# A change to a kernel

A Trainium2 kernel in raw Bass. Each change is traced through the code before it is run; then its result is given, and at the end why.

## The inputs

From the reference program:

~~~python
kernel_name = 'mk_adaln_d1_jaxref_r4_dd7f69'
_drawn_inputs = setup_inputs
def setup_inputs(seed: int=0):
    np.random.seed(seed)
    _w = jnp.asarray
    def _L0_attn_setup():
        import jax, jax.numpy as jnp
        import numpy as np
        BH = 32
        BW = 32
        key = jax.random.key(seed)
        k1, k2, k3, k4 = jax.random.split(key, 4)
        B, S, K, N = (2, 512, 1024, 1024)
        data = jax.random.normal(k1, (B, S, K), dtype=jnp.float32)
        weight = jax.random.normal(k2, (N, K), dtype=jnp.float32) * 0.02
        bias = jax.random.normal(k3, (N,), dtype=jnp.float32) * 0.02
        Nb, Kb = (N // BH, K // BW)
        block_on = jax.random.uniform(k4, (Nb, Kb)) < 0.3
        mask = jnp.repeat(jnp.repeat(block_on, BH, axis=0), BW, axis=1).astype(jnp.int32)
        return {'data': data, 'mask': mask, 'weight': weight, 'bias': bias}
    _L0_attn_in = _L0_attn_setup()
    def _L0_ffn_setup():
        import jax, jax.numpy as jnp
        import numpy as np
        D_MODEL = 1024
        D_FF = 2752
        def _dequant_matmul(x, w_int, s):
            w = w_int.astype(jnp.float32) * s
            return x @ w.T
        key = jax.random.key(seed)
        ks = jax.random.split(key, 7)
        x = jax.random.normal(ks[0], (4, 512, D_MODEL), dtype=jnp.float32)
        gate_w = jax.random.randint(ks[1], (D_FF, D_MODEL), -128, 128, dtype=jnp.int32)
        up_w = jax.random.randint(ks[2], (D_FF, D_MODEL), -128, 128, dtype=jnp.int32)
        down_w = jax.random.randint(ks[3], (D_MODEL, D_FF), -128, 128, dtype=jnp.int32)
        gate_s = jax.random.uniform(ks[4], (D_FF, 1), dtype=jnp.float32) * 0.01
        up_s = jax.random.uniform(ks[5], (D_FF, 1), dtype=jnp.float32) * 0.01
        down_s = jax.random.uniform(ks[6], (D_MODEL, 1), dtype=jnp.float32) * 0.01
        return {'x': x, 'gate_w': gate_w, 'gate_s': gate_s, 'up_w': up_w, 'up_s': up_s, 'down_w': down_w, 'down_s': down_s}
    _L0_ffn_in = _L0_ffn_setup()
    _L0_c = _w((lambda *s: np.random.randn(*s).astype(np.float32) * 0.05)(1, 1024))
    _L0_wmod = _w((lambda *s: np.random.randn(*s).astype(np.float32) * 0.05)(1024, 6 * 1024) * 1024 ** (-0.5))
    _d = {'L0_attn_data': _L0_attn_in['data'], 'L0_attn_mask': _L0_attn_in['mask'], 'L0_attn_weight': _L0_attn_in['weight'], 'L0_attn_bias': _L0_attn_in['bias'], 'L0_ffn_gate_w': _L0_ffn_in['gate_w'], 'L0_ffn_gate_s': _L0_ffn_in['gate_s'], 'L0_ffn_up_w': _L0_ffn_in['up_w'], 'L0_ffn_up_s': _L0_ffn_in['up_s'], 'L0_ffn_down_w': _L0_ffn_in['down_w'], 'L0_ffn_down_s': _L0_ffn_in['down_s'], 'L0_c': _L0_c, 'L0_wmod': _L0_wmod}
    _x0 = _d['L0_attn_data']
    _d['L0_attn_data'] = jax.random.normal(jax.random.fold_in(jax.random.key(seed), 1), (1, 2048, 1024), dtype=_x0.dtype)
    del _x0
    return _d
def setup_inputs(seed=0):
    import zlib
    import numpy as np
    out = dict(_drawn_inputs(seed))
    spreads = {}
    factors = {'L0_attn_bias': 7.937}
    for name, (base, spread) in spreads.items():
        noise = np.random.default_rng([zlib.crc32(name.encode()), seed]).standard_normal(out[name].shape)
        drawn = base * np.exp(spread * noise) if base else spread * noise
        out[name] = jnp.asarray(drawn.astype(out[name].dtype))
    for name, factor in factors.items():
        out[name] = (out[name] * factor).astype(out[name].dtype)
    return out
~~~

## The kernel

This version passes the check below. Parts that the changes do not touch are left out, as marked.

~~~python
from contextlib import ExitStack
import concourse.bass as bass
from concourse import mybir
F32 = mybir.dt.float32
F16 = mybir.dt.float16
I32 = mybir.dt.int32
ALU = mybir.AluOpType
ACT = mybir.ActivationFunctionType
AXX = mybir.AxisListType.X
P = 128
EPS = 1e-5
GATE_FLOOR = 0.25
def adaln_kernel(nc, data, mask, weight, bias, gate_w, gate_s, up_w, up_s, down_w, down_s, c_in, wmod, out):
    T, D = data.shape[1], data.shape[2]
    F = gate_w.shape[0]
    Q = 32
    A = P // Q
    KT = D // P
    KA = D // A
    NT = T // P
    H = 512
    FT = F // P
    FL = F - FT * P
    FA = FT * Q
    NF = FT + 1
    assert FL == P // 2 and NF % 2 == 0 and D == 2 * H and KA == KT * Q
    BT = H // P
    NB = T // H
    NQ = 4
    QB = D // Q // NQ
    FC = 3
    CF = FT // FC
    LO = 2048.0
    W_MAX = 128.0
    x_v = data.rearrange("o (n p) d -> (o n) p d", p=P)
    out_v = out.rearrange("o (n p) d -> (o n) p d", p=P)
    x1_d = nc.dram_tensor("x1_scratch", (NT, P, D), F32).ap()
    h_d = nc.dram_tensor("h_scratch", (NT, P, 2 * D), F16).ap()
    h_blk = h_d.rearrange("(b t) p e -> b p t e", t=BT)
    w_v = weight.rearrange("(q b j) (a k) -> q a j b k", q=NQ, j=Q, a=A)
    m_v = mask.rearrange("(q b j) (a k) -> q a j b k", q=NQ, j=Q, a=A)
# ... lines 42 to 46 left out
    with ExitStack() as ctx:
        ctx.enter_context(nc.allow_non_contiguous_dma(reason="the scales of the weights, once, 22 KB"))
        def sem(name):
            return ctx.enter_context(nc.semaphore(name))
        wgu = ctx.enter_context(nc.sbuf_tensor("wgu", [P, FT * 2 * D + D], F16))
        wgu_u = wgu[:, :].rearrange("p (u e) -> p u e", e=D)
        gbs = ctx.enter_context(nc.sbuf_tensor("gbs", [P, D], F32))
        small = ctx.enter_context(nc.sbuf_tensor("small", [P, 304], F32))
        WORK = nc.sbuf_bytes_remaining // 64 * 64
        work = ctx.enter_context(nc.sbuf_tensor("work", [P, WORK // 4], F32))
        top = [0, 0]
        def carve(phase, nbytes, dt=F32):
            o = top[phase]
            top[phase] = o + nbytes
            assert top[phase] <= WORK, (phase, top[phase], WORK)
            v = work[:, o // 4:(o + nbytes) // 4]
            return v if dt == F32 else v.bitcast(dt)
# ... lines 64 to 74 left out
        NS = 3
# ... lines 76 to 85 left out
        DC = A * CF * Q
# ... lines 87 to 89 left out
        wst = [pre[:, 2048 * k:2048 * (k + 1)] for k in range(2)]
        mst = [pre[:, 4096 + 2048 * k:4096 + 2048 * (k + 1)].bitcast(I32) for k in range(2)]
        NM = 3
        PIECE = KT * H
        mp = [pre[:, 8192 + PIECE * k:8192 + PIECE * (k + 1)] for k in range(NM)]
# ... lines 95 to 102 left out
        def cols(n):
            used[0] += n
            assert used[0] <= 304
            return small[:, used[0] - n:used[0]]
        cvec = cols(KT)
        csil = cols(KT)
        colm = cols(4 * KT)
        sgs = cols(NF)
        sus = cols(NF)
        msum = [cols(QB * KT) for _ in range(2)]
        bnst = [cols(12) for _ in range(2)]
        mv = [cols(2) for _ in range(2)]
        ve = [cols(1) for _ in range(2)]
        rstd = [cols(1) for _ in range(2)]
        mhalf = cols(1)
        eps = cols(1)
        one = cols(1)
        two = cols(1)
        bmx = cols(4)
        bma = cols(4)
        sc = cols(10)
        spare = cols(5)
        pA = ctx.enter_context(nc.psum_tensor("pA", [P, 4, H], F32))
        pB = ctx.enter_context(nc.psum_tensor("pB", [P, 4, H], F32))
        z1T, z2T = pB[:, 0:2, :], pB[:, 2:4, :]
        colp = pB[:, 2, 0:2 * KT]
        colp2 = pA[:, 3, 0:2 * KT]
        sump = pB[:, 3, 0:QB * KT]
        rowp = [pB[:, 2:4, :].rearrange("p h n -> p (h n)"),
                pB[:, 0:2, :].rearrange("p h n -> p (h n)")]
        consts_set = sem("consts_set")
        c_loaded = sem("c_loaded")
        silu_c_done = sem("silu_c_done")
        scales_loaded = sem("scales_loaded")
        bias_loaded = sem("bias_loaded")
        ds_loaded = sem("ds_loaded")
        piece_loaded = [sem(f"piece_loaded{k}") for k in range(NM)]
        dve_summed = sem("dve_summed")
        pool_summed = sem("pool_summed")
        piece_scaled = sem("piece_scaled")
        acc_used = sem("acc_used")
        cols2_copied = sem("cols2_copied")
        wm_loaded = [sem(f"wm_loaded{k}") for k in range(2)]
        mask_summed = sem("mask_summed")
        mask_total = sem("mask_total")
        mask_bits = sem("mask_bits")
        w_masked = sem("w_masked")
        w_turned = sem("w_turned")
        cols1_ready = sem("cols1_ready")
        cols2_ready = sem("cols2_ready")
        ga_ready = sem("ga_ready")
        gb_ready = sem("gb_ready")
        bounds_in = sem("bounds_in")
        bounds_out = sem("bounds_out")
        dve_step = sem("dve_step")
# ... lines 158 to 168 left out
        pair_free = sem("pair_free")
# ... lines 170 to 182 left out
        gu_done = sem("gu_done")
        silu_done = sem("silu_done")
        h2_done = sem("h2_done")
        h2hi_done = sem("h2hi_done")
        down_done = sem("down_done")
        down_read = sem("down_read")
        tmp_ready = sem("tmp_ready")
        scaled = sem("scaled")
        res_ready = sem("res_ready")
        x1_loaded = [sem(f"x1_loaded{k}") for k in range(4)]
        res_stored = [sem(f"res_stored{k}") for k in range(4)]
        PIECE_COUNT = [16 * (m // NM + 1) for m in range(12)]
        DVE_SUMMED = {0: 2, 1: 4, 2: 6, 3: 8, 4: 9, 5: 10, 6: 12, 8: 14, 10: 15}
        POOL_SUMMED = {7: 2, 9: 4, 11: 5}
        UNIT_INC = 16 * A
        ND = FC * (D // P) + 1
        primed = (h2_done, res_ready, dn_turned, dn_cast, down_read)
        PRIMED = 1
        NCONST = 12
        block = ctx.enter_context(nc.Block())
        class Tile:
            def __init__(self, j, o):
                self.j, self.o = j, o
                self.n, self.half, self.par = 2 * j + o, j + o // 2, o % 2
            def __add__(self, d):
                return Tile(self.j, self.o + d)
        LAST = NT - 1
        FIRST_LOOPED, PAIRS = 5, (NT - 8) // 2
        def static(t, lo, hi):
            return not isinstance(t.n, int) or lo <= t.n <= hi
        def each_tile(eng, step, first=0):
            for i in range(first, FIRST_LOOPED):
                step(Tile(0, i))
            with eng.Fori(0, PAIRS) as j:
                step(Tile(j, FIRST_LOOPED))
                step(Tile(j, FIRST_LOOPED + 1))
            for i in range(FIRST_LOOPED + 2 * PAIRS, NT + 1):
                step(Tile(0, i))
        def units(t):
            if static(t, 2, LAST):
                for s in range(NS):
                    r = NS * (t.o - 2) + s
                    yield s, 2 * NS * t.j + r, NS * t.j + r // 2, r % 2
            if not static(t, 0, LAST - 1) and static(t, 0, LAST):
                yield 0, NS * (NT - 2), FT, 0
        NU = 2 * FT + 1
        assert NS * (NT - 2) == 2 * FT
        def trailing(t):
            return {0: [], 1: [], 2: [], 3: [Tile(0, 0), Tile(0, 1)]}.get(t.n if isinstance(t.n, int) else None, [t + (-2)])
        def halves_of(v, h, src):
            if v in (2, 5):
                return [(acc[v][:, h * H:(h + 1) * H], src)]
            by_tile = acc[v].rearrange("p (c a i) -> p a c i", c=KT, a=A)
            return [(by_tile[:, 2 * h + k], src[:, k * KA:(k + 1) * KA].rearrange("p (c i) -> p c i", c=KT))
                    for k in range(A // 2)]
        def wait_summed(eng, m):
            if m in DVE_SUMMED:
                eng.wait_ge(dve_summed, DVE_SUMMED[m])
            else:
                eng.wait_ge(pool_summed, POOL_SUMMED[m])
        @block.sync
        def _(sp):
            def load_x(t):
                sp.dma_start(xt[t.par], x_v[t.n]).then_inc(x_loaded[t.par], 16)
            def load_piece(m):
                if m >= NM:
                    wait_summed(sp, m - NM)
                dst = mp[m % NM].rearrange("p (t n) -> p t n", t=KT)
                sp.dma_start(dst, mod_v[:, :, m * H:(m + 1) * H]).then_inc(piece_loaded[m % NM], 16)
            def load_units(t):
                for s, u, c, g in units(t):
                    if static(t, 3, NT):
                        sp.wait_ge(unit_turned, u - NS + 1)
                    dst = stg[s].rearrange("p (b k) -> p b k", b=A)
                    for a in range(A):
                        rows = slice(Q * a, Q * (a + 1))
                        if isinstance(c, int) and c == FT:
                            for gg in range(2):
                                sp.dma_start(dst[rows, 2 * gg:2 * gg + 2], gu_l[gg][a]).then_inc(unit_loaded[s], 16)
                        else:
                            sp.dma_start(dst[rows], gu_v[g][c, a]).then_inc(unit_loaded[s], 16)
            def load_quarter(q):
                if q >= 2:
                    sp.wait_ge(w_turned, q - 1)
                for a in range(A):
                    rows = slice(Q * a, Q * (a + 1))
                    sp.dma_start(mst[q % 2].rearrange("p (b k) -> p b k", b=QB)[rows], m_v[q, a])\
                      .then_inc(wm_loaded[q % 2], 16)
                    sp.dma_start(wst[q % 2].rearrange("p (b k) -> p b k", b=QB)[rows], w_v[q, a])\
                      .then_inc(wm_loaded[q % 2], 16)
            load_x(Tile(0, 0))
            load_piece(0)
            load_piece(1)
            load_x(Tile(0, 1))
            load_piece(2)
            load_piece(3)
            for q in range(NQ):
                load_quarter(q)
            load_piece(4)
            load_piece(5)
            for i in range(2):
                sp.wait_ge(x_copied, i + 1)
                sp.wait_ge(z_done[0], i + 1)
                load_x(Tile(0, i + 2))
            for m in range(6, 10):
                load_piece(m)
            def step(t):
                if static(t, 1, LAST - 3):
                    sp.wait_ge(z_done[0], t.n + 2)
                    sp.wait_ge(xg_ready, t.n + 2)
                    load_x(t + 3)
                if static(t, 1, LAST - 1):
                    load_units(t + 1)
                if isinstance(t.n, int) and t.n == 1:
                    load_piece(10)
                    load_piece(11)
            each_tile(sp, step, 1)
            sp.wait_ge(t_done[0], NT)
            sp.dma_start(ds, down_s.rearrange("n o -> o n").to_broadcast([P, D])).then_inc(ds_loaded, 16)
            def load_h(b):
                sp.dma_start(hT_in, h_blk[b].rearrange("p t e -> p t e")).then_inc(ht_loaded, 16)
# ... lines 304 to 309 left out
            def load_dn(v, dq, fq):
                sp.wait_ge(dn_turned, v + PRIMED)
                for a in range(A):
                    dst = dstg[Q * a:Q * (a + 1), 0:DC].rearrange("p (b k) -> p b k", b=A)
                    sp.dma_start(dst, dn_v[dq, fq, a]).then_inc(dn_loaded, 16)
# ... lines 315 to 322 left out
            G = 2 * BT
            def load_x1(b, g):
                if not isinstance(b, int) or b or g >= 4:
                    sp.wait_ge(res_stored[g % 4], 32 * b + 16 * (g // 4))
                sp.dma_start(io[g % 4], x1_d[BT * b + g // 2, :, (g % 2) * H:(g % 2 + 1) * H])\
                  .then_inc(x1_loaded[g % 4], 16)
            def store_block(b, last):
                for k in range(2):
                    sp.wait_ge(x1_stored[k], 16 * NT // 2)
# ... lines 332 to 351 left out
        def _(pool):
# ... lines 353 to 369 left out
            def link(*ins):
                for i in ins:
                    i.then_inc(pool_step, 1)
                steps[0] += len(ins)
                pool.wait_ge(pool_step, steps[0])
            def rstd_of(L, n):
                pool.wait_ge(mv_done[L], n + 1)
                pool.tensor_tensor(ve[L], mv[L][:, 1:2], eps, ALU.add).then_inc(ve_done[L], 1)
                pool.wait_ge(ve_done[L], n + 1)
                pool.tensor_tensor(rstd[L], ve[L], mhalf, ALU.pow).then_inc(rstd_done[L], 1)
            def add_bias(t):
                pool.wait_ge(x_loaded[t.par], 16 * t.half + 16)
                pool.tensor_tensor(xg[t.par], xt[t.par], gab, ALU.add).then_inc(xg_ready, 1)
            rstd_of(0, 0)
            pool.tensor_copy(xg[0], xt[0]).then_inc(x_copied, 1)
            rstd_of(0, 1)
            pool.tensor_copy(xg[1], xt[1]).then_inc(x_copied, 1)
            for q in range(NQ):
                pool.wait_ge(mask_bits, q + 1)
                w = wst[q % 2].rearrange("p (b i) -> p b i", i=Q)
                bits = msum[q % 2].rearrange("p (b o) -> p b o", o=1).to_broadcast([P, QB * KT, Q])
                pool.tensor_tensor(w, w, bits, ALU.mult).then_inc(w_masked, 1)
            def sum_right(v):
                pool.wait_ge(piece_scaled, v - 2)
                if v < 5:
                    pool.wait_ge(acc_used, v - 1)
                w = mp[(2 * v + 1) % NM].rearrange("p (t n) -> p t n", t=KT)
                n = KT // 2
                while n > 1:
                    link(pool.tensor_tensor(w[:, 0:n], w[:, 0:n], w[:, n:2 * n], ALU.add))
                    n //= 2
                for (dst, a), (_, b) in zip(halves_of(v, 1, w[:, 0]), halves_of(v, 1, w[:, 1])):
                    pool.tensor_tensor(dst, a, b, ALU.add).then_inc(pool_summed, 1)
            def lo_part(r):
                pool.wait_ge(hi_ready, r.n + 1)
                pool.tensor_tensor(hs[r.par][:, 1, :], hf, hs[r.par][:, 0, :], ALU.subtract).then_inc(lo_ready, 1)
                pool.wait_ge(lo_ready, r.n + 1)
                pool.dma_start(h_d[r.n], hs[r.par].rearrange("p s e -> p (s e)")).then_inc(h_stored[r.par], 16)
            def step(t):
                tile = t.n if isinstance(t.n, int) else None
                if tile == 3:
                    pool.wait_ge(bounds_in, 4)
                    pool.partition_all_reduce(bma, bmx, P, bass.bass_isa.ReduceOp.max).then_inc(bounds_out, 1)
                if static(t, 0, LAST - 2):
                    rstd_of(0, t.n + 2)
                if tile == 0:
                    pool.wait_ge(ga_ready, 1)
                    pool.wait_ge(x_copied, 2)
                    for i in range(2):
                        pool.tensor_tensor(xg[i], xg[i], gab, ALU.add).then_inc(xg_ready, 1)
                for r in trailing(t):
                    lo_part(r)
                if static(t, 0, LAST):
                    rstd_of(1, t.n)
                    pool.wait_ge(x1_ready, t.n + 1)
                if static(t, 0, LAST - 2):
                    add_bias(t + 2)
                if static(t, 0, LAST):
                    pool.dma_start(x1_d[t.n], x1[t.par]).then_inc(x1_stored[t.par], 16)
                if tile in (0, 1, 3):
                    sum_right({0: 3, 1: 4, 3: 5}[tile])
            each_tile(pool, step)
            lo_part(Tile(0, LAST))
            def finish(q, k, loaded):
                pool.wait_ge(down_read, q + 1 + PRIMED)
                pool.tensor_tensor(tmp, tmp, gbs[:, (k % 2) * H:(k % 2 + 1) * H], ALU.mult).then_inc(scaled, 1)
                pool.wait_ge(scaled, q + 1)
                pool.wait_ge(x1_loaded[k], loaded)
                pool.tensor_tensor(io[k], tmp, io[k], ALU.add).then_inc(res_ready, 1)
            pool.wait_ge(gb_ready, 1)
            with pool.Fori(0, 2 * NB) as r:
                for k in range(4):
                    finish(4 * r + k, k, 16 * r + 16)
        @block.scalar
        def _(act):
            act.wait_ge(consts_set, NCONST)
            act.dma_start(cvec, c_in.rearrange("o (p t) -> (o p) t", p=P)).then_inc(c_loaded, 16)
            act.wait_ge(c_loaded, 16)
            act.activation(csil, cvec, ACT.Silu).then_inc(silu_c_done, 1)
            wait_summed(act, 0)
            act.dma_start(gab, bias.rearrange("(o n) -> o n", o=1).to_broadcast([P, D])).then_inc(bias_loaded, 16)
            for s_in, s_col, r in ((gate_s, sgs, 0), (up_s, sus, P // 2)):
                for a in range(A):
                    src = s_in[FA * a:FA * (a + 1), :].rearrange("(c i) o -> i (c o)", i=Q)
                    act.dma_start(s_col[Q * a:Q * (a + 1), 0:FT], src).then_inc(scales_loaded, 16)
                act.dma_start(s_col[r:r + FL, FT:NF], s_in[FT * P:F, :]).then_inc(scales_loaded, 16)
            act.wait_ge(acc_used, 2)
            act.activation(colm[:, 0:KT], colp[:, 0:KT], ACT.Copy).then_inc(cols1_ready, 1)
            act.activation(colm[:, KT:2 * KT], colp[:, KT:2 * KT], ACT.Copy, bias=1.0).then_inc(cols1_ready, 1)
            act.wait_ge(cols1_ready, 2)
            def shift_scale(dst, src, L):
                for c in range(KT):
                    last = act.activation(dst[:, c, :], src[:, c, :], ACT.Identity,
                                          scale=colm[:, (2 * L + 1) * KT + c:(2 * L + 1) * KT + c + 1],
                                          bias=colm[:, 2 * L * KT + c:2 * L * KT + c + 1])
                return last
            z1T_c = z1T.rearrange("p h (c t) -> p (h c) t", t=P)
            z2T_c = z2T.rearrange("p h (c t) -> p (h c) t", t=P)
            hf_c = hf.rearrange("p (c t) -> p c t", c=KT)
            def turn_out(t):
                act.wait_ge(t_done[0], t.n + 1)
                if static(t, 2, NT):
                    act.wait_ge(attn_done, t.n - 1)
                shift_scale(hT1[t.par], z1T_c, 0).then_inc(hT1_ready, 1)
            turn_out(Tile(0, 0))
            def second_input(r):
                act.wait_ge(t_done[1], r.n + 1)
                if static(r, 1, NT):
                    act.wait_ge(lo_ready, r.n)
                shift_scale(hf_c, z2T_c, 1).then_inc(hf_ready, 1)
                act.wait_ge(hf_ready, r.n + 1)
                if static(r, 2, NT):
                    act.wait_ge(h_stored[r.par], 16 * r.half)
                act.activation(hs[r.par][:, 0, :], hf, ACT.Copy).then_inc(hi_ready, 1)
            def scale_right(v):
                m = 2 * v + 1
                act.wait_ge(piece_loaded[m % NM], PIECE_COUNT[m])
                w = mp[m % NM].rearrange("p (t n) -> p t n", t=KT)
                for t in range(KT):
                    last = act.activation(w[:, t], w[:, t], ACT.Copy, scale=csil[:, t:t + 1])
                last.then_inc(piece_scaled, 1)
            def step(t):
                tile = t.n if isinstance(t.n, int) else None
                if static(t, 0, LAST - 1):
                    turn_out(t + 1)
                if tile in (1, 2):
                    scale_right(tile + 2)
                if tile == 2:
                    act.wait_ge(w_turned, NQ)
                if tile == 3:
                    act.wait_ge(cols2_ready, 2)
                    second_input(Tile(0, 0))
                for s, u, c, g in units(t):
                    act.wait_ge(unit_turned, u + 1)
                    act.activation(wgu_u[:, 2 * c + g, :], trn[s], ACT.Copy).then_inc(unit_cast, 1)
                for r in trailing(t):
                    if tile != 3 or r.n:
                        second_input(r)
                if tile == 3:
                    scale_right(5)
                if tile == FIRST_LOOPED - 1:
                    wait_summed(act, 10)
                    wait_summed(act, 11)
            each_tile(act, step)
            def tile_out(n, c, k):
                act.wait_ge(gu_done, n + 1)
                act.wait_ge(h2_done, n + PRIMED)
                act.activation(silu, pA[:, 2 * k, :], ACT.Silu, scale=sgs[:, bass.ds(c, 1)]).then_inc(silu_done, 1)
                act.wait_ge(h2_done, n + 1 + PRIMED)
                act.activation(h2[:, 0, c, :], pA[:, 2 * k + 1, :], ACT.Copy, scale=1.0 / LO).then_inc(h2hi_done, 1)
            def last_tile_out(n):
                k, lo_h, up_h = 2 * ((NF - 1) % 2), slice(0, FL), slice(FL, P)
                act.wait_ge(gu_done, n + 1)
                act.wait_ge(h2_done, n + PRIMED)
                act.activation(silu[up_h], pA[lo_h, k, :], ACT.Silu, scale=sgs[lo_h, FT:NF]).then_inc(silu_done, 1)
                act.wait_ge(h2_done, n + 1 + PRIMED)
                act.activation(h2[lo_h, 0, FT, :], pA[up_h, k, :], ACT.Copy, scale=1.0 / LO)
                act.activation(h2[up_h, 0, FT, :], pA[up_h, k, :], ACT.Copy, scale=1.0 / LO).then_inc(h2hi_done, 1)
            def dn_out(v, dq, fq):
                act.wait_ge(dn_turned, v + 1 + PRIMED)
                dst = wd[:, CF * fq:CF * (fq + 1), bass.ds(P * dq, P)]
                act.activation(dst, dtrn[:, 0:DC].rearrange("p (c d) -> p c d", c=CF), ACT.Copy).then_inc(dn_cast, 1)
            def last_dn_out():
                act.wait_ge(dn_turned, ND + PRIMED)
                act.activation(wd[0:FL, FT, :], dtrn[0:FL, :], ACT.Copy)
                act.activation(wd[FL:P, FT, :], dtrn[FL:P, :], ACT.Copy, scale=1.0 / LO).then_inc(dn_cast, 1)
            def out_half(q, k):
                act.wait_ge(down_done, q + 1)
                act.wait_ge(res_ready, q + PRIMED)
                act.activation(tmp, pB[:, 2 * k, :], ACT.Copy).then_inc(tmp_ready, 1)
            def down_out(b):
                with act.Fori(0, BT) as ts:
                    for k in range(2):
                        out_half(2 * BT * b + 2 * ts + k, k)
# ... lines 544 to 569 left out
        def _(pe):
            def transpose(L, t):
                z, dst, taken = ((z1, z1T, hT1_ready), (z2, z2T, hf_ready))[L]
                zc = z.rearrange("p (c k) -> p c k", c=KT)
                pe.wait_ge(z_done[L], t.n + 1)
                if static(t, 1, NT):
                    pe.wait_ge(taken, t.n)
                for c in range(KT):
                    last = pe.transpose(dst[:, c // 4, (c % 4) * P:(c % 4 + 1) * P], zc[:, c], ident)
                last.then_inc(t_done[L], 1)
            def attend(t, h):
                if h == 0:
                    pe.wait_ge(hT1_ready, t.n + 1)
                    if static(t, 2, NT):
                        pe.wait_ge(pair_free, t.n - 1)
                for c in range(KT):
                    last = pe.matmul(pA[:, 2 * t.par + h, :], hT1[t.par][:, c, :], wT[:, c, h * H:(h + 1) * H],
                                     start=(c == 0), stop=(c == KT - 1))
                if h == 1:
                    last.then_inc(attn_done, 1)
            def columns(v, dst):
                for h in range(2):
                    wait_summed(pe, 2 * v + h)
                for c in range(KT):
                    last = pe.matmul(dst[:, c:c + 1], acc[v][:, P * c:P * (c + 1)], one, start=True, stop=True)
                last.then_inc(acc_used, 1)
            def gate_row(v, dst):
                for h in range(2):
                    wait_summed(pe, 2 * v + h)
                for h in range(2):
                    last = pe.matmul(dst[:, h * H:(h + 1) * H], two.to_broadcast([P, P]), acc[v][:, h * H:(h + 1) * H],
                                     start=True, stop=True)
                last.then_inc(acc_used, 1)
            def mask_total_of(q):
                pe.wait_ge(mask_summed, q + 1)
                pe.matmul(sump, blk1, msum[q % 2], start=True, stop=True).then_inc(mask_total, 1)
            pe.wait_ge(consts_set, NCONST)
            transpose(0, Tile(0, 0))
            for v in range(2):
                columns(v, colp[:, KT * v:KT * (v + 1)])
            mask_total_of(0)
            transpose(0, Tile(0, 1))
            mask_total_of(1)
            mask_total_of(2)
            pe.wait_ge(w_turned, NQ // 2)
            attend(Tile(0, 0), 0)
            mask_total_of(3)
            attend(Tile(0, 1), 0)
            pe.wait_ge(w_turned, NQ)
            attend(Tile(0, 0), 1)
            gate_row(2, rowp[0])
            transpose(0, Tile(0, 2))
            attend(Tile(0, 1), 1)
            def step(t):
                tile = t.n if isinstance(t.n, int) else None
                if static(t, 0, LAST):
                    attend(t, 0)
                if tile == 3:
                    for v in (3, 4):
                        columns(v, colp2[:, KT * (v - 3):KT * (v - 2)])
                if static(t, 0, LAST - 1):
                    transpose(0, t + 1)
                if tile == LAST:
                    gate_row(5, rowp[1])
                if tile != 3:
                    transpose(1, t + (-2))
                if tile == 3:
                    pe.wait_ge(cols2_copied, 1)
                if static(t, 0, LAST):
                    attend(t, 1)
                if tile == 3:
                    transpose(1, Tile(0, 1))
            each_tile(pe, step, 2)
            def gate_up(b, n, c, k):
                pe.wait_ge(ht_loaded, 16 * b + 16)
                pe.wait_ge(pair_free, NT + n - 1)
                for g in range(2):
                    for kc in range(KT):
                        for s in range(2):
                            last = pe.matmul(pA[:, 2 * k + g, :], wgu_u[:, 2 * c + g, P * kc:P * (kc + 1)], hT[:, s, kc],
                                             start=(kc == 0 and s == 0), stop=(kc == KT - 1 and s == 1))
                last.then_inc(gu_done, 1)
            def last_gate_up(n):
                pe.wait_ge(pair_free, NT + n - 1)
                for kc in range(KT):
                    for s in range(2):
                        last = pe.matmul(pA[:, 2 * ((NF - 1) % 2), :], wgu_u[:, 2 * FT, P * kc:P * (kc + 1)], hT[:, s, kc],
                                         start=(kc == 0 and s == 0), stop=(kc == KT - 1 and s == 1))
                last.then_inc(gu_done, 1)
            def down(b, ts, k):
                q = 2 * BT * b + 2 * ts + k
                pe.wait_ge(pair_free, NT + NF * b + FT)
                for c in range(FT):
                    for s in range(2):
                        pe.matmul(pB[:, 2 * k + s, :], h2[:, s, c, bass.ds(P * ts, P)], wd[:, c, k * H:(k + 1) * H],
                                  start=(c == 0), stop=(c == FT - 1 and s == 1))
                pe.wait_ge(pair_free, NT + NF * b + NF)
                pe.matmul(pB[:, 2 * k, :], h2[:, 0, FT, bass.ds(P * ts, P)], wd[:, FT, k * H:(k + 1) * H],
                          start=False, stop=True).then_inc(down_done, 1)
                pe.wait_ge(down_read, q + PRIMED)
# ... lines 670 to 690 left out
        def _(dve):
            steps = [0]
            def link(*ins):
                for i in ins:
                    i.then_inc(dve_step, 1)
                steps[0] += len(ins)
                dve.wait_ge(dve_step, steps[0])
            def stats(L, n, src):
                for h in range(2):
                    dve.bn_stats(bnst[L][:, 6 * h:6 * h + 6], src[:, h * H:(h + 1) * H])
                dve.drain()
                dve.bn_aggr(mv[L], bnst[L]).then_inc(mv_done[L], 1)
            def normalise(L, t):
                z, src = ((z1, xt[t.par]), (z2, x1[t.par]))[L]
                dve.wait_ge(rstd_done[L], t.n + 1)
                if static(t, 1, NT):
                    dve.wait_ge(t_done[L], t.n)
                dve.tensor_scalar(z.rearrange("p (c a i) -> p a c i", c=KT, a=A),
                                  src.rearrange("p (a c i) -> p a c i", c=KT, a=A),
                                  mv[L][:, 0:1], rstd[L], ALU.subtract, ALU.mult).then_inc(z_done[L], 1)
            def norm1(t):
                dve.wait_ge(x_loaded[t.par], 16 * t.half + 16)
                stats(0, t.n, xt[t.par])
                normalise(0, t)
            def residual(t):
                dve.wait_ge(attn_done, t.n + 1)
                if static(t, 2, NT):
                    dve.wait_ge(x1_stored[t.par], 16 * t.half)
                ps = pA[:, 2 * t.par:2 * t.par + 2, :].rearrange("p h n -> p (h n)")
                dve.tensor_tensor(x1[t.par], ps, ga, ALU.mult).then_inc(pair_free, 1)
                dve.wait_ge(pair_free, t.n + 1)
                dve.wait_ge(xg_ready, t.n + 1)
                dve.tensor_tensor(x1[t.par], x1[t.par], xg[t.par], ALU.add).then_inc(x1_ready, 1)
                dve.wait_ge(x1_ready, t.n + 1)
                stats(1, t.n, x1[t.par])
            def turn_units(t):
                for s, u, c, g in units(t):
                    dve.wait_ge(unit_loaded[s], UNIT_INC * (t.n - 1) if not (isinstance(c, int) and c == FT)
                                else UNIT_INC * (NT - 2) + 2 * UNIT_INC)
                    if static(t, 3, NT):
                        dve.wait_ge(unit_cast, u - NS + 1)
                    dve.transpose(trn[s].rearrange("p (c b i) -> p c b i", c=KT, b=A),
                                  stg[s].rearrange("p (b c i) -> p c b i", b=A, c=KT)).then_inc(unit_turned, 1)
            def clamp_gate(dst, tmp_row, src):
                link(dve.tensor_scalar(tmp_row, src, 0.0, -0.5, ALU.is_ge, ALU.add))
                link(dve.tensor_scalar(dst.bitcast(I32), src.bitcast(I32), 0x7FFFFFFF, None, ALU.bitwise_and))
                link(dve.scalar_tensor_tensor(out=dst, in0=dst, scalar=2 * GATE_FLOOR, in1=tmp_row,
                                              op0=ALU.max, op1=ALU.mult))
            def sum_half(v, h):
                m = 2 * v + h
                dve.wait_ge(piece_loaded[m % NM], PIECE_COUNT[m])
                if v in (2, 3, 4):
                    dve.wait_ge(acc_used, v - 1)
                w = mp[m % NM].rearrange("p (t n) -> p t n", t=KT)
                link(*[dve.tensor_scalar(dst, src, csil[:, 0:1], None, ALU.mult) for dst, src in halves_of(v, h, w[:, 0])])
                for t in range(1, KT):
                    sums = [dve.scalar_tensor_tensor(out=dst, in0=src, scalar=csil[:, t:t + 1], in1=dst,
                                                     op0=ALU.mult, op1=ALU.add) for dst, src in halves_of(v, h, w[:, t])]
                    if t < KT - 1:
                        link(*sums)
                for i in sums:
                    i.then_inc(dve_summed, 1)
            def mask_sums(q):
                dve.wait_ge(wm_loaded[q % 2], 2 * A * 16 * (q // 2 + 1))
                dve.tensor_reduce(msum[q % 2], mst[q % 2].rearrange("p (b i) -> p b i", i=Q), AXX, ALU.add)\
                   .then_inc(mask_summed, 1)
            dve.wait_ge(consts_set, NCONST)
            norm1(Tile(0, 0))
            norm1(Tile(0, 1))
            dve.wait_ge(silu_c_done, 1)
            for m in range(4):
                sum_half(m // 2, m % 2)
            mask_sums(0)
            for q in range(NQ):
                dve.wait_ge(mask_total, q + 1)
                dve.tensor_scalar(msum[q % 2], sump, 0.0, None, ALU.is_gt).then_inc(mask_bits, 1)
                if q + 1 < NQ:
                    mask_sums(q + 1)
                dve.wait_ge(w_masked, q + 1)
                dve.transpose(wT[:, :, QB * Q * q:QB * Q * (q + 1)].rearrange("p c (b i) -> p c b i", i=Q),
                              wst[q % 2].rearrange("p (b c i) -> p c b i", b=QB, c=KT)).then_inc(w_turned, 1)
            for h in range(2):
                sum_half(2, h)
            def gate_a():
                dve.wait_ge(acc_used, 3)
                clamp_gate(ga, x1[1], rowp[0])
                dve.wait_ge(bias_loaded, 16)
                dve.tensor_tensor(gab, gab, ga, ALU.mult).then_inc(ga_ready, 1)
                dve.wait_ge(ga_ready, 1)
            def scales():
# ... lines 781 to 783 left out
                link(dve.tensor_copy(s_b, colp2[:, 0:KT]))
                dve.tensor_scalar(one_cb, colp2[:, KT:2 * KT], 1.0, None, ALU.add).then_inc(cols2_copied, 1)
                dve.wait_ge(cols2_copied, 1)
                for k, v in enumerate((one_cb, s_b, sgs, sus)):
# ... lines 788 to 793 left out
                def power(bound, p, s, inv):
                    link(dve.tensor_scalar(bound, bound, 2.0 ** -60, 2.0 ** 60, ALU.max, ALU.min))
                    link(dve.tensor_scalar(p.bitcast(I32), bound.bitcast(I32), 0x7F800000, None, ALU.bitwise_and))
                    link(dve.tensor_scalar(s.bitcast(I32), p.bitcast(I32), -1.0, float((2 * 127 + 14) << 23),
                                           ALU.mult, ALU.add))
                    link(dve.tensor_scalar(inv, p, 2.0 ** -14, None, ALU.mult))
# ... lines 800 to 807 left out
                link(dve.tensor_scalar(sus, sus, i1, s2, ALU.mult, ALU.mult))
                dve.tensor_scalar(one_cb, one_cb, s1, None, ALU.mult).then_inc(cols2_ready, 1)
                dve.tensor_scalar(s_b, s_b, s1, None, ALU.mult).then_inc(cols2_ready, 1)
            def gate_b():
                dve.wait_ge(acc_used, 6)
                clamp_gate(gbs[:, :], sgn, rowp[1])
                dve.wait_ge(ds_loaded, 16)
                dve.scalar_tensor_tensor(out=gbs[:, :], in0=gbs[:, :], scalar=sc[:, 9:10], in1=ds,
                                         op0=ALU.mult, op1=ALU.mult).then_inc(gb_ready, 1)
            def step(t):
                tile = t.n if isinstance(t.n, int) else None
                late_units = tile in (2, 3)
                if tile == 3:
                    scales()
                if not late_units:
                    turn_units(t)
                if static(t, 0, LAST - 2):
                    norm1(t + 2)
                if tile == 0:
                    gate_a()
                if static(t, 1, NT):
                    normalise(1, t + (-1))
                if static(t, 0, LAST):
                    residual(t)
                if late_units:
                    turn_units(t)
                if tile in (0, 1, 3):
                    sum_half({0: 3, 1: 4, 3: 5}[tile], 0)
            each_tile(dve, step)
            gate_b()
            def tile_out(n, c, k):
                dve.wait_ge(silu_done, n + 1)
                up = pA[:, 2 * k + 1, :]
                dve.scalar_tensor_tensor(out=up, in0=up, scalar=sus[:, bass.ds(c, 1)], in1=silu, op0=ALU.mult, op1=ALU.mult)\
                   .then_inc(h2_done, 1)
                dve.wait_ge(h2_done, n + 1 + PRIMED)
                dve.wait_ge(h2hi_done, n + 1)
                dve.scalar_tensor_tensor(out=h2[:, 1, c, :], in0=h2[:, 0, c, :], scalar=-LO, in1=up,
                                         op0=ALU.mult, op1=ALU.add).then_inc(pair_free, 1)
            def last_tile_out(n):
                up_h = slice(FL, P)
                dve.wait_ge(silu_done, n + 1)
                up = pA[up_h, 2 * ((NF - 1) % 2), :]
                dve.scalar_tensor_tensor(out=up, in0=up, scalar=sus[up_h, FT:NF], in1=silu[up_h], op0=ALU.mult,
                                         op1=ALU.mult).then_inc(h2_done, 1)
                dve.wait_ge(h2_done, n + 1 + PRIMED)
                dve.wait_ge(h2hi_done, n + 1)
                dve.scalar_tensor_tensor(out=h2[up_h, 0, FT, :], in0=h2[up_h, 0, FT, :], scalar=-LO, in1=up,
                                         op0=ALU.mult, op1=ALU.add).then_inc(pair_free, 1)
            def turn_dn(v):
                dve.wait_ge(dn_loaded, A * 16 * (v + 1))
                dve.wait_ge(dn_cast, v + PRIMED)
                dve.transpose(dtrn[:, 0:DC].rearrange("p (c b i) -> p c b i", c=CF, b=A),
                              dstg[:, 0:DC].rearrange("p (b c i) -> p c b i", b=A, c=CF)).then_inc(dn_turned, 1)
            def down_out(b):
                with dve.Fori(0, BT) as ts:
                    for k in range(2):
                        dve.wait_ge(tmp_ready, 2 * BT * b + 2 * ts + k + 1)
                        dve.scalar_tensor_tensor(out=tmp, in0=pB[:, 2 * k + 1, :], scalar=1.0 / LO, in1=tmp,
                                                 op0=ALU.mult, op1=ALU.add).then_inc(down_read, 1)
            tile_out(0, 0, 0)
            tile_out(1, 1, 1)
# ... lines 870 to 889 left out
_INS = ['L0_attn_data', 'L0_attn_mask', 'L0_attn_weight', 'L0_attn_bias', 'L0_ffn_gate_w', 'L0_ffn_gate_s',
        'L0_ffn_up_w', 'L0_ffn_up_s', 'L0_ffn_down_w', 'L0_ffn_down_s', 'L0_c', 'L0_wmod']
def kernel(**inputs):
# ... lines 893 to 897 left out
    for name in _INS:
        a = np.ascontiguousarray(inputs[name])
        arrays[f"in_{name}"] = a
        args.append(nc.dram_tensor(f"in_{name}", a.shape, mybir.dt.from_np(a.dtype), kind="ExternalInput").ap())
    shape = np.asarray(inputs['L0_attn_data']).shape
    out = nc.dram_tensor("out_0", shape, F32, kind="ExternalOutput").ap()
# ... lines 904 to 907 left out
~~~

## The check

Each version is built for the chip and then run in the instruction-level simulator with its race detector on. The run must end, and the outputs must be finite and agree with the reference within bounds. A version can fail by a data race, a semaphore race, a deadlock, NaN or inf, wrong values, a read of memory that it has not written, or a refusal by the build. The simulator fills memory that was never written with NaN and refuses most reads of bytes that still belong to an earlier tile. The race detector takes semaphore waits and drains, with what follows from them, as order. Queue order serves between TensorE's matmuls and transposes, except in the row-tile case below; on another engine it does not order a compute instruction's write after an earlier compute instruction's read, whatever the distance. It also counts as data races, when nothing orders them, two engines on one PSUM bank and 32-partition quadrant, reads included; two matmuls from different row tiles of one tiling mode into one bank and quadrant; and two Pool instructions in which different Q7 cores both read or both write the same 16 partitions, the cores being counted from each operand's start partition. A wait on an engine's compute instruction covers its earlier compute instructions. Most reads of SBUF or PSUM bytes last written under another tensor's name are refused, padding included.

## Change 1, to the kernel above

~~~diff
--- before.py
+++ after.py
@@ -126,7 +126,7 @@
         pB = ctx.enter_context(nc.psum_tensor("pB", [P, 4, H], F32))
         z1T, z2T = pB[:, 0:2, :], pB[:, 2:4, :]
         colp = pB[:, 2, 0:2 * KT]
-        colp2 = pA[:, 3, 0:2 * KT]
+        colp2 = pA[:, 1, 0:2 * KT]
         sump = pB[:, 3, 0:QB * KT]
         rowp = [pB[:, 2:4, :].rearrange("p h n -> p (h n)"),
                 pB[:, 0:2, :].rearrange("p h n -> p (h n)")]
@@ -142,7 +142,8 @@
         piece_scaled = sem("piece_scaled")
         acc_used = sem("acc_used")
         cols2_copied = sem("cols2_copied")
-        wm_loaded = [sem(f"wm_loaded{k}") for k in range(2)]
+        m_loaded = [sem(f"m_loaded{k}") for k in range(2)]
+        w_loaded = [sem(f"w_loaded{k}") for k in range(2)]
         mask_summed = sem("mask_summed")
         mask_total = sem("mask_total")
         mask_bits = sem("mask_bits")
@@ -192,8 +193,8 @@
         x1_loaded = [sem(f"x1_loaded{k}") for k in range(4)]
         res_stored = [sem(f"res_stored{k}") for k in range(4)]
         PIECE_COUNT = [16 * (m // NM + 1) for m in range(12)]
-        DVE_SUMMED = {0: 2, 1: 4, 2: 6, 3: 8, 4: 9, 5: 10, 6: 12, 8: 14, 10: 15}
-        POOL_SUMMED = {7: 2, 9: 4, 11: 5}
+        DVE_SUMMED = {0: 2, 2: 4, 3: 6, 4: 7, 5: 8, 6: 10, 8: 12, 10: 13}
+        POOL_SUMMED = {1: 2, 7: 4, 9: 6, 11: 7}
         UNIT_INC = 16 * A
         ND = FC * (D // P) + 1
         primed = (h2_done, res_ready, dn_turned, dn_cast, down_read)
@@ -228,7 +229,7 @@
         NU = 2 * FT + 1
         assert NS * (NT - 2) == 2 * FT
         def trailing(t):
-            return {0: [], 1: [], 2: [], 3: [Tile(0, 0), Tile(0, 1)]}.get(t.n if isinstance(t.n, int) else None, [t + (-2)])
+            return {0: [], 1: [], 2: [], 3: [Tile(0, 0)], 4: [Tile(0, 1), Tile(0, 2)]}.get(t.n if isinstance(t.n, int) else None, [t + (-2)])
         def halves_of(v, h, src):
             if v in (2, 5):
                 return [(acc[v][:, h * H:(h + 1) * H], src)]
@@ -263,13 +264,17 @@
                             sp.dma_start(dst[rows], gu_v[g][c, a]).then_inc(unit_loaded[s], 16)
             def load_quarter(q):
                 if q >= 2:
+                    sp.wait_ge(mask_summed, q - 1)
+                for a in range(A):
+                    rows = slice(Q * a, Q * (a + 1))
+                    sp.dma_start(mst[q % 2].rearrange("p (b k) -> p b k", b=QB)[rows], m_v[q, a])\
+                      .then_inc(m_loaded[q % 2], 16)
+                if q >= 2:
                     sp.wait_ge(w_turned, q - 1)
                 for a in range(A):
                     rows = slice(Q * a, Q * (a + 1))
-                    sp.dma_start(mst[q % 2].rearrange("p (b k) -> p b k", b=QB)[rows], m_v[q, a])\
-                      .then_inc(wm_loaded[q % 2], 16)
                     sp.dma_start(wst[q % 2].rearrange("p (b k) -> p b k", b=QB)[rows], w_v[q, a])\
-                      .then_inc(wm_loaded[q % 2], 16)
+                      .then_inc(w_loaded[q % 2], 16)
             load_x(Tile(0, 0))
             load_piece(0)
             load_piece(1)
@@ -384,14 +389,9 @@
             pool.tensor_copy(xg[0], xt[0]).then_inc(x_copied, 1)
             rstd_of(0, 1)
             pool.tensor_copy(xg[1], xt[1]).then_inc(x_copied, 1)
-            for q in range(NQ):
-                pool.wait_ge(mask_bits, q + 1)
-                w = wst[q % 2].rearrange("p (b i) -> p b i", i=Q)
-                bits = msum[q % 2].rearrange("p (b o) -> p b o", o=1).to_broadcast([P, QB * KT, Q])
-                pool.tensor_tensor(w, w, bits, ALU.mult).then_inc(w_masked, 1)
             def sum_right(v):
-                pool.wait_ge(piece_scaled, v - 2)
-                if v < 5:
+                pool.wait_ge(piece_scaled, {0: 1, 3: 2, 4: 3, 5: 4}[v])
+                if v in (3, 4):
                     pool.wait_ge(acc_used, v - 1)
                 w = mp[(2 * v + 1) % NM].rearrange("p (t n) -> p t n", t=KT)
                 n = KT // 2
@@ -400,6 +400,13 @@
                     n //= 2
                 for (dst, a), (_, b) in zip(halves_of(v, 1, w[:, 0]), halves_of(v, 1, w[:, 1])):
                     pool.tensor_tensor(dst, a, b, ALU.add).then_inc(pool_summed, 1)
+            sum_right(0)
+            for q in range(NQ):
+                pool.wait_ge(mask_bits, q + 1)
+                pool.wait_ge(w_loaded[q % 2], A * 16 * (q // 2 + 1))
+                w = wst[q % 2].rearrange("p (b i) -> p b i", i=Q)
+                bits = msum[q % 2].rearrange("p (b o) -> p b o", o=1).to_broadcast([P, QB * KT, Q])
+                pool.tensor_tensor(w, w, bits, ALU.mult).then_inc(w_masked, 1)
             def lo_part(r):
                 pool.wait_ge(hi_ready, r.n + 1)
                 pool.tensor_tensor(hs[r.par][:, 1, :], hf, hs[r.par][:, 0, :], ALU.subtract).then_inc(lo_ready, 1)
@@ -446,6 +453,15 @@
             act.dma_start(cvec, c_in.rearrange("o (p t) -> (o p) t", p=P)).then_inc(c_loaded, 16)
             act.wait_ge(c_loaded, 16)
             act.activation(csil, cvec, ACT.Silu).then_inc(silu_c_done, 1)
+            def scale_right(v):
+                m = 2 * v + 1
+                act.wait_ge(piece_loaded[m % NM], PIECE_COUNT[m])
+                w = mp[m % NM].rearrange("p (t n) -> p t n", t=KT)
+                for t in range(KT):
+                    last = act.activation(w[:, t], w[:, t], ACT.Copy, scale=csil[:, t:t + 1])
+                last.then_inc(piece_scaled, 1)
+            act.wait_ge(silu_c_done, 1)
+            scale_right(0)
             wait_summed(act, 0)
             act.dma_start(gab, bias.rearrange("(o n) -> o n", o=1).to_broadcast([P, D])).then_inc(bias_loaded, 16)
             for s_in, s_col, r in ((gate_s, sgs, 0), (up_s, sus, P // 2)):
@@ -481,13 +497,6 @@
                 if static(r, 2, NT):
                     act.wait_ge(h_stored[r.par], 16 * r.half)
                 act.activation(hs[r.par][:, 0, :], hf, ACT.Copy).then_inc(hi_ready, 1)
-            def scale_right(v):
-                m = 2 * v + 1
-                act.wait_ge(piece_loaded[m % NM], PIECE_COUNT[m])
-                w = mp[m % NM].rearrange("p (t n) -> p t n", t=KT)
-                for t in range(KT):
-                    last = act.activation(w[:, t], w[:, t], ACT.Copy, scale=csil[:, t:t + 1])
-                last.then_inc(piece_scaled, 1)
             def step(t):
                 tile = t.n if isinstance(t.n, int) else None
                 if static(t, 0, LAST - 1):
@@ -502,8 +511,8 @@
                 for s, u, c, g in units(t):
                     act.wait_ge(unit_turned, u + 1)
                     act.activation(wgu_u[:, 2 * c + g, :], trn[s], ACT.Copy).then_inc(unit_cast, 1)
-                for r in trailing(t):
-                    if tile != 3 or r.n:
+                if tile != 3:
+                    for r in trailing(t):
                         second_input(r)
                 if tile == 3:
                     scale_right(5)
@@ -624,21 +633,24 @@
                 tile = t.n if isinstance(t.n, int) else None
                 if static(t, 0, LAST):
                     attend(t, 0)
-                if tile == 3:
-                    for v in (3, 4):
-                        columns(v, colp2[:, KT * (v - 3):KT * (v - 2)])
                 if static(t, 0, LAST - 1):
                     transpose(0, t + 1)
                 if tile == LAST:
                     gate_row(5, rowp[1])
-                if tile != 3:
+                if tile == 4:
+                    transpose(1, Tile(0, 1))
+                elif tile != 3:
                     transpose(1, t + (-2))
-                if tile == 3:
+                if tile == 4:
                     pe.wait_ge(cols2_copied, 1)
                 if static(t, 0, LAST):
                     attend(t, 1)
                 if tile == 3:
-                    transpose(1, Tile(0, 1))
+                    pe.wait_ge(pair_free, 3)
+                    for v in (3, 4):
+                        columns(v, colp2[:, KT * (v - 3):KT * (v - 2)])
+                if tile == 4:
+                    transpose(1, Tile(0, 2))
             each_tile(pe, step, 2)
             def gate_up(b, n, c, k):
                 pe.wait_ge(ht_loaded, 16 * b + 16)
@@ -751,15 +763,16 @@
                 for i in sums:
                     i.then_inc(dve_summed, 1)
             def mask_sums(q):
-                dve.wait_ge(wm_loaded[q % 2], 2 * A * 16 * (q // 2 + 1))
+                dve.wait_ge(m_loaded[q % 2], A * 16 * (q // 2 + 1))
                 dve.tensor_reduce(msum[q % 2], mst[q % 2].rearrange("p (b i) -> p b i", i=Q), AXX, ALU.add)\
                    .then_inc(mask_summed, 1)
             dve.wait_ge(consts_set, NCONST)
             norm1(Tile(0, 0))
+            dve.wait_ge(silu_c_done, 1)
+            sum_half(0, 0)
             norm1(Tile(0, 1))
-            dve.wait_ge(silu_c_done, 1)
-            for m in range(4):
-                sum_half(m // 2, m % 2)
+            for h in range(2):
+                sum_half(1, h)
             mask_sums(0)
             for q in range(NQ):
                 dve.wait_ge(mask_total, q + 1)
~~~

### Trace

1. The hunks, in order.
 - `colp2` moves from `pA` bank 3 to `pA` bank 1.
 - `wm_loaded` splits into `m_loaded` and `w_loaded`.
 - `DVE_SUMMED` and `POOL_SUMMED` are renumbered, with piece 1 moved to Pool.
 - `trailing` gives tile 3 [0] and tile 4 [1, 2].
 - `load_quarter` loads the mask after `mask_summed` and the weights after `w_turned`.
 - Pool: `sum_right` gets a table for `piece_scaled`, `sum_right(0)` is added, and the mask product waits on `w_loaded`.
 - ScalarE: `scale_right` is defined earlier, `scale_right(0)` is added, and tile 3 runs only `second_input(Tile(0, 0))`.
 - PE: `columns(3)` and `columns(4)` go to the end of step 3, `transpose(1, 1)` and `transpose(1, 2)` go into step 4, and the `cols2_copied` wait goes to step 4.
 - DVE: `mask_sums` waits on `m_loaded`. `sum_half(0, 0)` precedes `norm1(Tile(0, 1))`, and `sum_half(0, 1)` is gone.

2. Counts of sums. `halves_of` yields A/2 = 2 pieces, or 1 for v in (2, 5). DVE order is m = 0, 2, 3, 4, 5, 6, 8, 10, with totals 2, 4, 6, 7, 8, 10, 12, 13. Pool order is m = 1, 7, 9, 11, with totals 2, 4, 6, 7. Both tables agree. `piece_scaled` rises for v = 0, 3, 4, 5 as 1, 2, 3, 4, which equals the table in `sum_right`.

3. Could piece 1 in `mp[1]` be overwritten or read early? ScalarE waits `piece_loaded[1]` ≥ 16, scales eight slices in place, and increments on the last. Pool waits `piece_scaled` ≥ 1 and halves 8 to 4 to 2 slices with `link` waits between. It then writes `acc[0]` tiles a = 2, 3, while DVE writes a = 0, 1, so the bytes are disjoint. `load_piece(4)` waits `pool_summed` ≥ 2. The increment of `piece_loaded[1]` to 32 therefore follows the wait for 16, and no semaphore race arises. `csil` is written by the Silu and read by ScalarE after `act.wait_ge(silu_c_done, 1)`. The product and the add are SBUF operands in fp32, legal on both engines.

4. Who guards `acc[0]` for its readers? `columns(0)` waits `wait_summed` for m = 0 (dve 2) and m = 1 (pool 2). DVE's later v = 2 sum waits `acc_used` ≥ 1, after that matmul. Pool's v = 3 and v = 4 still wait for 2 and 3, as `v - 1` gave. The placement of `acc` is in left-out lines and is not guessed.

5. DVE start. `norm1(0)`, then piece 0, then `norm1(1)`. Is `mv[0]` overwritten while `normalise(0)` reads it? `stats` has `dve.drain()` before `bn_aggr`, which closes that. `bnst` was read by the first `bn_aggr`, and `rstd_done` ≥ 1 follows from its `mv_done`. SP issues x0, p0, p1, x1, p2 without waiting and p3 after `dve_summed` ≥ 2, so DVE always gets its data. Pool runs both `rstd_of` before `sum_right(0)`, so `norm1(1)` is not held by it.

6. Mask quarters. For q = 2, the mask DMA waits `mask_summed` ≥ 1, so `mst[0]` has been read. `m_loaded[0]` goes 64 then 128, and `mask_sums(0)` has already met 64. The weight DMA waits `w_turned` ≥ 1, which follows `w_masked` ≥ 1 and Pool's wait for `w_loaded[0]` ≥ 64. For q = 3, the thresholds are `mask_summed` ≥ 2 and `w_turned` ≥ 2. Does the DVE transpose see the loaded weights? `w_masked` is incremented by a Pool product issued after the `w_loaded` wait, so that chain covers the DMA. `msum[(q+1) % 2]` is overwritten only after iteration q-1 waited `w_masked` ≥ q. SP next needs `mask_summed`, given by DVE's `mask_sums(1)` before its `w_masked` wait, so no cycle forms.

7. The new `colp2` bank. Tile 2 uses `pA` banks 0, 1 and tile 3 uses 2, 3. PE's `pe.wait_ge(pair_free, 3)` means `residual(2)` has read banks 0 and 1. The columns then write bank 1. Next, `attend(4, 0)` writes bank 0 only, while `scales()` reads bank 1. `attend(4, 1)` writes bank 1 after `cols2_copied` ≥ 1, whose increment is on the second read, behind the linked first one. `start=True` clears bits in bank 1 only. The PSUM page limits the zero region to that bank, so bank 0 keeps its bits.

8. Does step 3 hang? DVE's step 3 opens with `scales()`, whose first lines are left out; presumably they wait for `acc_used` 5. PE step 3 needs `hT1_ready` ≥ 4 (ScalarE step 2's first act), `z_done[0]` ≥ 5 (`norm1(4)`, DVE step 2) and `pair_free` ≥ 3 (DVE step 2). It also needs sums 6 to 9 from tiles 0 and 1. None depends on DVE step 3. Pool enters tile 3 after `x1_ready` ≥ 3, also step 2, and serves `bounds_out`.

9. DVE step 3, `normalise(1, 2)`, waits `t_done[1]` ≥ 2, now from PE step 4. PE step 4 needs `hT1_ready` ≥ 5 (`turn_out(4)`, ScalarE step 3, first) and `z_done[0]` ≥ 6 (`norm1(5)`, before `normalise(1, 2)`). Then `transpose(1, 1)` needs `z_done[1]` ≥ 2 and `hf_ready` ≥ 1. The latter is `second_input(0)`, which needs `cols2_ready` ≥ 2 from `scales()` and stands before ScalarE's `units`. All are earlier, so DVE continues to `residual(3)` with `attn_done` ≥ 4 from PE step 3, then to the late units that ScalarE awaits.

10. Step 4. `transpose(1, 2)` needs `z_done[1]` ≥ 3 and `hf_ready` ≥ 2. `second_input(1)` gives the second, with `t_done[1]` ≥ 2 and `lo_ready` ≥ 1 from Pool's tile 3 `lo_part(0)`. `second_input(2)` needs `t_done[1]` ≥ 3, `lo_ready` ≥ 2 and `h_stored[0]` ≥ 16. Pool's `lo_part(1)` comes after `rstd_of(0, 6)`, which DVE feeds before `normalise(1, 3)`. That one waits `t_done[1]` ≥ 3, met by PE's end of step 4. `lo_part(2)` precedes `rstd_of(1, 4)`, and nothing in it needs `residual(4)`. `z2T` and `hf` stay guarded by the `hf_ready` and `lo_ready` waits.

11. Loop and end. At tile 5, PE transposes 3, ScalarE and Pool trail 3, and DVE waits `t_done[1]` ≥ 4. At tile 16 the trailing tile is 14, as before. Each stream runs tiles 0 to 15 once. ScalarE's tile 3 and 4 lists match Pool's, and its tile 4 list matches PE's. `scale_right(5)` precedes `sum_right(5)` without a cycle, since its preceding units need only DVE step 3.

12. Weighing. No count or order fails in the printed lines. The riskiest access is the columns' write into `pA` bank 1, closed by `pe.wait_ge(pair_free, 3)` before it and `pe.wait_ge(cols2_copied, 1)` after. What remains is the hidden head of `scales` and buffer overlaps. The forecast is a pass.

Verdict before the run: it passes the check (chance of passing: 88 in 100).

### Result

The version passed the check.

## Why change 1 passed

A near version failed with a data race:

~~~text
RaceCondition: Single-core race (core 0)
READ(small) without proper synchronization with prior op WRITE(small) which is Activation instruction #2, but this READ is only synchronized with Activation instructions through #0.
Prior Instruction I-968 : ACT Activation wait:S[c_loaded]>=16 out=[dt.float32@small_set+8:[[304, 128], [1, 8]]] in=[dt.float32@small_set:[[304, 128], [1, 8]], 0, 1, 0] func=ActivationFunctionType.Silu  update:S[silu_c_done]++1
[cut]
~~~

From that version to this one:

~~~diff
--- before.py
+++ after.py
@@ -461,4 +461,5 @@
                     last = act.activation(w[:, t], w[:, t], ACT.Copy, scale=csil[:, t:t + 1])
                 last.then_inc(piece_scaled, 1)
+            act.wait_ge(silu_c_done, 1)
             scale_right(0)
             wait_summed(act, 0)
@@ -507,9 +508,11 @@
                 if tile == 3:
                     act.wait_ge(cols2_ready, 2)
+                    second_input(Tile(0, 0))
                 for s, u, c, g in units(t):
                     act.wait_ge(unit_turned, u + 1)
                     act.activation(wgu_u[:, 2 * c + g, :], trn[s], ACT.Copy).then_inc(unit_cast, 1)
-                for r in trailing(t):
-                    second_input(r)
+                if tile != 3:
+                    for r in trailing(t):
+                        second_input(r)
                 if tile == 3:
                     scale_right(5)
~~~

The version holds because the moved accesses in the printed lines are ordered by semaphore waits, by the drain in `stats`, or by queue order between TensorE instructions. The easiest place to break was the early `scale_right(0)` on ScalarE. It reads `csil[:, t:t + 1]` as its scale, and `csil` is written on the same engine by `act.activation(csil, cvec, ACT.Silu).then_inc(silu_c_done, 1)`. Queue order does not make that read safe. The Vector engine page of the Trainium skill reports a ScalarE accumulator output used as the next op's `scale` read stale without a semaphore. `act.wait_ge(silu_c_done, 1)` directly before `scale_right(0)` supplies the order.

The near version lacked that line. Its message names the pair's write, I-968, the Silu with `silu_c_done++1`, writing eight columns of `small`, and a READ of `small` that was synchronized only with Activation instructions through #0. The reader is not printed; likely it is the first scaling in `scale_right(0)`. The rule that decides is the checker's, stated under "The check" and applied in the message: it takes semaphore waits and drains as order, so a ScalarE read needs one of them after its ScalarE producer.

The moved `columns` writes are kept right by `pe.wait_ge(pair_free, 3)` before them and `pe.wait_ge(cols2_copied, 1)` before `attend(4, 1)`. The near version also differed in where `second_input(Tile(0, 0))` stood; its run ended at the `small` race, so that placement's effect is not run.

On a chip. No chip run of this version is shown, and a pass in the simulator leaves that open.

The trace in hindsight. The forecast was right. Step 3 decided it: it quoted `act.wait_ge(silu_c_done, 1)` as closing the read of `csil`, the line whose lack failed the near version. Step 12 ranked the bank 1 write as riskiest, which was a real risk with its closing waits correctly named. Recounted: DVE totals 2, 4, 6, 7, 8, 10, 12, 13; Pool totals 2, 4, 6, 7; `piece_scaled` 1 to 4; all agree. Step 8 rested on a guess about the left-out head of `scales` ("presumably they wait for `acc_used` 5"), and step 4 left the placement of `acc` open; the pass settles both for the simulator only.

To carry over. When work is moved to just behind its operand's producer on the same ScalarE queue, check for a semaphore wait between the write and the read, scale operands included.
